# A change to a kernel

A Trainium2 kernel in raw Bass. Each change is traced through the code before it is run; then its result is given, and at the end why.

## The inputs

From the reference program:

~~~python
kernel_name = 'mk_adaln_ffn_d1_seqx_r2_a35757'
_drawn_inputs = setup_inputs
def setup_inputs(seed: int=0):
    np.random.seed(seed)
    _w = jnp.asarray
    def _rec_inputs():
        import jax
        import jax.numpy as jnp
        _rk = jax.random.key(seed)
        x = 0.5 + 0.2887 * jax.random.normal(jax.random.fold_in(_rk, 1), (8, 1024, 512), jnp.float32)
        _lenS = 1024 - jax.random.randint(jax.random.fold_in(_rk, 7), (8,), 0, max(1, 1024 // 4) + 1, jnp.int32)
        _lenS2 = 1024 - jax.random.randint(jax.random.fold_in(_rk, 8), (8,), 0, max(1, 1024 // 4) + 1, jnp.int32)
        condB_zX = jax.random.uniform(jax.random.fold_in(_rk, 11), (8,), jnp.float32, 0.0, 0.983423)
        condB_zY = jax.random.uniform(jax.random.fold_in(_rk, 12), (8,), jnp.float32, 0.0, 0.979075)
        condB_zR = jax.random.uniform(jax.random.fold_in(_rk, 13), (8,), jnp.float32, 0.0, 0.9968)
        return (x, condB_zX, condB_zY, condB_zR)
    x, condB_zX, condB_zY, condB_zR = _rec_inputs()
    def _L0_cond_setup():
        import jax, jax.numpy as jnp
        import numpy as np
        key = jax.random.key(seed)
        k1, k2, k3, k4 = jax.random.split(key, 4)
        B, H, W = (64, 512, 512)
        return {'y': jax.random.uniform(k1, (B, H, W), dtype=jnp.float32), 'zX': jax.random.uniform(k2, (B, 1), dtype=jnp.float32), 'zY': jax.random.uniform(k3, (B, 1), dtype=jnp.float32), 'zR': jax.random.uniform(k4, (B, 1), dtype=jnp.float32), 'dx': 1, 'dy': 1}
    _L0_cond_all = _L0_cond_setup()
    _L0_cond_in = {k: v for k, v in _L0_cond_all.items() if k in ()}
    del _L0_cond_all
    def _L0_ffn_setup():
        import jax, jax.numpy as jnp
        import numpy as np
        LORA_DIM = 16
        LORA_TOKEN_INDEX = 1
        B, S, D, H = (4, 1024, 512, 2048)
        key = jax.random.key(seed)
        ks = jax.random.split(key, 6)
        x = jax.random.normal(ks[0], (B, S, D), dtype=jnp.float32)
        W1 = jax.random.normal(ks[1], (H, D), dtype=jnp.float32) * 0.02
        b1 = jnp.zeros((H,), dtype=jnp.float32)
        W2 = jax.random.normal(ks[2], (D, H), dtype=jnp.float32) * 0.02
        b2 = jnp.zeros((D,), dtype=jnp.float32)
        scale = jnp.asarray(0.001, dtype=jnp.float32)
        return {'x': x, 'W1': W1, 'b1': b1, 'W2': W2, 'b2': b2, 'scale': scale}
    _L0_ffn_all = _L0_ffn_setup()
    _L0_ffn_in = {k: v for k, v in _L0_ffn_all.items() if k in ('W1', 'b1', 'W2', 'b2', 'scale')}
    del _L0_ffn_all
    return {'x': x, 'condB_zX': condB_zX, 'condB_zY': condB_zY, 'condB_zR': condB_zR, 'L0_ffn_W1': _L0_ffn_in['W1'], 'L0_ffn_b1': _L0_ffn_in['b1'], 'L0_ffn_W2': _L0_ffn_in['W2'], 'L0_ffn_b2': _L0_ffn_in['b2'], 'L0_ffn_scale': _L0_ffn_in['scale']}
def setup_inputs(seed=0):
    import zlib
    import numpy as np
    out = dict(_drawn_inputs(seed))
    spreads = {'L0_ffn_b1': (0.0, 0.1), 'L0_ffn_b2': (0.0, 0.1)}
    factors = {'condB_zR': 3.461}
    for name, (base, spread) in spreads.items():
        noise = np.random.default_rng([zlib.crc32(name.encode()), seed]).standard_normal(out[name].shape)
        drawn = base * np.exp(spread * noise) if base else spread * noise
        out[name] = jnp.asarray(drawn.astype(out[name].dtype))
    for name, factor in factors.items():
        out[name] = (out[name] * factor).astype(out[name].dtype)
    return out
~~~

## The kernel

This version passes the check below. Parts that the changes do not touch are left out, as marked.

~~~python
import concourse.bass as bass
from concourse import mybir
from contextlib import ExitStack
def adaln_ffn_kernel(nc: bass.Bass, xT, xs, x, xn, pk, w1, w2, b2, out):
    f32 = mybir.dt.float32
    f32r = mybir.dt.float32r
    ALU = mybir.AluOpType
    ACT = mybir.ActivationFunctionType
    B, S, D = 8, 1024, 512
    NK, NI = 16, 8
    EP = nc.dram_tensor("ep_scratch", (B * 8, D), f32, kind="Internal").ap()
    UV = nc.dram_tensor("uv_scratch", (NI, 2, 128, 512), f32, kind="Internal").ap()
    TD = nc.dram_tensor("td_scratch", (NI, 128, 512), f32, kind="Internal").ap()
    ctx = ExitStack()
    with ctx:
        def sb(name, shape, dt=f32):
            return ctx.enter_context(nc.sbuf_tensor(name, shape, dt))
        def sems(names):
            return [ctx.enter_context(nc.semaphore(n)) for n in names.split()]
        with ExitStack() as early:
            x0 = early.enter_context(nc.sbuf_tensor("x0", [128, 8, 1024], f32))
            DG = early.enter_context(nc.sbuf_tensor("DG", [128, 4, 128], f32))
            wz = early.enter_context(nc.sbuf_tensor("wz", [128, 256], mybir.dt.bfloat16))
            ON = early.enter_context(nc.sbuf_tensor("ON", [128, 128], f32))
            DE = early.enter_context(nc.sbuf_tensor("DE", [128, 3, 4, 128], f32))
            SA = early.enter_context(nc.sbuf_tensor("SA", [128, 4, 16], f32))
            tb0 = early.enter_context(nc.sbuf_tensor("tb0", [128, 4, 16], f32))
            s0 = early.enter_context(nc.sbuf_tensor("s0", [128, 5, 2, 512], f32))
# ... lines 29 to 38 left out
        y1 = sb("y1", [128, 4, 512])
        y2 = sb("y2", [128, 4, 512])
        SS = sb("SS", [128, 2, 512])
        X = sb("X", [128, 6, 130])
# ... lines 43 to 49 left out
        PK = sb("PK", [128, 160])
        XS = sb("XS", [128, 6, 18])
        SC = sb("SC", [128, 2, 4, 8])
# ... lines 53 to 55 left out
        po = [ctx.enter_context(nc.psum_tensor(f"po{t}", [128, 512], f32)) for t in range(4)]
        ph = [ctx.enter_context(nc.psum_tensor(f"ph{t}", [128, 512], f32)) for t in range(4)]
# ... lines 58 to 71 left out
        s_w1lB, s_w1lT, s_w1lQ, s_top0, s_top1, s_top3 = sems("s_w1lB s_w1lT s_w1lQ s_top0 s_top1 s_top3")
        s_w2f, s_w2h, s_w2l, s_ev, s_scal, s_sc = sems("s_w2f s_w2h s_w2l s_ev s_scal s_sc")
        s_sq, s_md, s_mt, s_mul, s_fin, s_tile = sems("s_sq s_md s_mt s_mul s_fin s_tile")
        s_S1, s_S2, s_S3, s_S4 = sems("s_S1 s_S2 s_S3 s_S4")
        s_sd, s_st = sems("s_sd1 s_sd2"), sems("s_st1 s_st2")
        s_yh = sems(" ".join(f"s_yh{s}" for s in range(7)))
# ... lines 78 to 81 left out
        d_e1, d_e2, d_td, d_us, d_vs, d_xr, d_xa = sems("d_e1 d_e2 d_td d_us d_vs d_xr d_xa")
        d_x = sems(" ".join(f"d_x{n}" for n in range(9)))
        d_r, d_q, d_w = sems("d_r0 d_r1"), sems("d_q0 d_q1"), sems("d_w0 d_w1 d_w2 d_w3")
        d_U, d_V, d_o = sems("d_U0 d_U1"), sems("d_V0 d_V1"), sems("d_o0 d_o1 d_o2 d_o3")
        def pairs(b, i):
            return 8 * b + i + 1
        def strassen(b, i):
            return 8 * (b - 1) + i + 1
        def summed(b, i):
            return 8 * b + i - 1
        def quads(b, i):
            return 8 * b + i - 1
        def parts(b, s):
            return b + 1 if s in (0, 1, 5, 6) else b
        def steps(b, h, i):
            return 16 * b + 8 * h + i + 1
        def late(b, h, i, t=0):
            return 22 * b + 11 * h + i + t + 1
        def tiles2(b, n):
            return 16 * b + n + 1
        def slot2(b, n):
            return n % 4 if b == 0 and n < 12 else n % 2
        def before2(b, n):
            if b:
                return (b, n - 2) if n > 1 else (b - 1, n + 14)
            return b, n - 4 if n < 14 else n - 2
        def w2s_at(b, n):
            k = slot2(b, n)
            return W2s[:, k, :] if k < 2 else SS[:, k - 2, :]
        def loads(b, n):
            if b:
                return 16 * (8 * b + n // 2 - 2)
            return 16 * (n // 4 + 1 if n < 14 else 5)
        def evs(b, h, t):
            return 8 * b + 4 * h + t + 1
        def half_of(b, i):
            return 16 * (4 * (b - 1) + i // 2 + 1)
        def added(b, i):
            return 16 * (4 * b + i // 2)
        def at_sum(b, n):
            return 8 * b + n - 2
        def at_mul(b, n):
            return 8 * b + n
        def at_fin(b, n):
            return 8 * b + n - 2
        def at_tile(b, n):
            return 8 * b + n + 1
        Xs = [x0[:, n, 0:780].rearrange("p (r s) -> p r s", r=6) for n in range(8)] + [X[:, :, :]]
        def four(a):
            return a.rearrange("p (c s) -> p c s", c=4)
        def flat(a):
            return a.rearrange("p a q -> p (a q)")
        def ytile(n):
            return (y1, y2)[n // 4][:, :, 128 * (n % 4):128 * (n % 4) + 128]
        def x_at(b, n):
            x_ = Xs[8 if b else n]
            return [x_[:, r:r + 4, c:c + 128] for r, c in ((1, 1), (0, 1), (2, 1), (1, 0), (1, 2))]
        def sums_at(b, n):
            pair = SS if b else s0[:, n - 1 if n < 4 else n - 3, :, :]
            return four(pair[:, 0, :]), four(pair[:, 1, :])
        def x_done(b, n):
            return (d_x[8], 16 * (8 * b + n - 7)) if b else (d_x[n], 16)
# ... lines 144 to 146 left out
        def yh_at(s):
            return yh0[:, s, :, :] if s < 5 else yh1[:, s - 5, :, :]
        def yl_at(s):
            return yl0[:, s, :, :] if s < 5 else yl1[:, s - 5, :, :]
        def pair_at(b, h, i):
            return (i + 6) % 8 if (b, h) == (0, 1) else i
        def tile_of(b, h, i, lt):
            return 2 * pair_at(b, h, i) + (1 - h if lt == 0 else h)
        def second(i):
            return (0, 0) if i == 0 else (1, 0 if i % 2 else 2)
        def raw_at(i):
            return UVs[:, 2 * (i % 2):2 * (i % 2) + 2, :] if i in (2, 3, 6, 7) else R1[:, i % 2, :, :]
        def four_blocks(i):
            r = raw_at(i)
            return r.rearrange("p h (a q) -> p (h a) q", a=2) if i in (2, 3, 6, 7) else r
        def rows2(b, j):
            return EB2[:, :, :] if b or j in (0, 3) else Ts[:, 2 * j - 2:2 * j, :].rearrange("p a (c q) -> p (a c) q", c=2)
        def rows2_done(b, j):
            if b:
                return d_e2, 16 * (4 * b + j - 2)
            return ((s_rows2, 1), (d_f1, 16), (d_f2, 16), (d_e2, 16))[j]
        def bank_of(b, h, i, lt):
            if h == 0:
                return ph[i % 2 if lt else 2 + i % 2]
            return ph[i % 4 if lt else (i + 2) % 4]
        block = ctx.enter_context(nc.Block())
        @block.sync
        def _(e):
            def load_X(b, n):
                if (b, n) > (1, 0):
                    pb, pn = (b, n - 1) if n else (b - 1, 7)
                    e.wait_ge(s_mul, at_mul(pb, pn))
                    e.wait_ge(s_mt, at_sum(pb, pn))
                e.dma_start(X[:, :, :].rearrange("p r s -> p (r s)"), xT[b, n]).then_inc(d_x[8], 16)
            def load_x0(n):
                e.dma_start(Xs[n].rearrange("p r s -> p (r s)"), xT[0, n]).then_inc(d_x[n], 16)
            def load_EB1(b, i):
                if (b, i) == (0, 4):
                    e.wait_ge(d_ep, 16)
                else:
                    pb, pi = (b, i - 1) if i else (b - 1, 7)
                    e.wait_ge(s_outer, summed(pb, pi))
                r = 8 * b + i // 2
                e.dma_start(EB1[:, :], EP[r:r + 1, 256 * (i % 2):256 * (i % 2) + 256].broadcast_to([128, 256])).then_inc(d_e1, 16)
            def load_EB2(b, j):
                if b == 0 and j < 3:
                    e.wait_ge(d_ep, 16)
                elif b == 0:
                    e.wait_ge(s_w2f, 4)
                else:
                    pb, pn = (b, 4 * j - 1) if j else (b - 1, 15)
                    e.wait_ge(s_w2f, tiles2(pb, pn))
                e.dma_start(rows2(b, j), bass.AP(EP.tensor, (8 * b + 4) * D + 128 * j,
                                                 [[0, 128], [D, 4], [1, 128]])).then_inc(rows2_done(b, j)[0], 16)
            def load_W2(b, n):
                if b == 0 and n in (2, 3):
                    e.wait_ge(d_ep, 16)
                elif b or n > 3:
                    e.wait_ge(s_w2l, tiles2(*before2(b, n)))
                e.dma_start(w2s_at(b, n), w2[n ^ 1]).then_inc(d_w[slot2(b, n)], 16)
            def store_T(b, i):
                e.wait_ge(s_top3, strassen(b, i))
                e.dma_start(TD[i].rearrange("p (a q) -> p a q", a=2), Ts[:, 2:4, :]).then_inc(d_td, 16)
            def store_U(b, i):
                e.wait_ge(s_cpU, strassen(b, i))
                e.dma_start(UV[i, 0], UVs[:, 1, :]).then_inc(d_us, 16)
            def store_V(b, i):
                e.wait_ge(s_cpV, strassen(b, i))
                e.dma_start(UV[i, 1], UVs[:, 2, :]).then_inc(d_vs, 16)
            def load_U(b, i):
                e.wait_ge(d_us, 16 * strassen(b, i))
                if i < 2:
                    e.wait_ge(d_us, 16 * strassen(b, 7))
                    e.wait_ge(d_vs, 16 * strassen(b, 7))
                else:
                    e.wait_ge(s_c21, strassen(b, i - 2))
                e.dma_start(UVs[:, 1 + i % 2, :], UV[i, 0]).then_inc(d_U[i % 2], 16)
            def load_V(b, i):
                e.wait_ge(d_vs, 16 * strassen(b, i))
                if i == 0:
                    e.wait_ge(s_c11, strassen(b, 7))
                elif i > 1:
                    e.wait_ge(s_c22, strassen(b, i - 2))
                elif b > 1:
                    e.wait_ge(s_c22, strassen(b - 1, 7))
                e.dma_start(UVs[:, 3 * (i % 2), :], UV[i, 1]).then_inc(d_V[i % 2], 16)
            def keep_W1(i):
                e.wait_ge(d_r[i % 2], added(0, i))
                e.dma_start(UV[i].rearrange("h p q -> p h q"),
                            R1[:, i % 2, :, :].rearrange("p (h a) q -> p h (a q)", h=2)).then_inc(d_keep[i % 2], 16)
            def load_W1(i):
                q = pair_at(0, 1, i)
                e.wait_ge(d_keep[q % 2], 16 * (q // 2))
                if i < 6:
                    e.wait_ge(s_w1lB, 2 + i)
                    dst = raw_at(i).rearrange("p (h a) q -> p h (a q)", h=2)
                else:
                    e.wait_ge(s_w1lQ, quads(0, i - 4))
                    dst = raw_at(i)
                e.dma_start(dst, UV[q].rearrange("h p q -> p h q")).then_inc(d_back[i % 2], 16)
            def load_Q(b, i):
                e.wait_ge(d_td, 16 * strassen(b, i))
                if i > 1:
                    e.wait_ge(s_w1lQ, quads(b, i - 2))
                else:
                    e.wait_ge(s_w1lT, strassen(b, 7))
                s = i % 2
                e.dma_start(R1[:, 1, 2 * s:2 * s + 2, :], TD[i].rearrange("p (a q) -> p a q", a=2)).then_inc(d_q[s], 16)
            def load_xr(b, h):
                for t in range(4):
                    if b or h:
                        e.wait_ge(d_o[t], 16 * (2 * b + h))
                nb = b + h
                if nb == 0:
                    e.wait_ge(s_ep, 1)
                elif nb < B:
                    e.wait_ge(s_yl[2], nb)
                e.dma_start(xr[:, :, :], bass.AP(x.tensor, (b * S + 512 * h) * D,
                                                 [[D, 128], [128 * D, 4], [1, D]])).then_inc(d_xr, 16)
            def store_out(b, h, t):
                e.wait_ge(s_ev, evs(b, h, t))
                e.dma_start(out[b, 512 * h + 128 * t:512 * h + 128 * t + 128, :], xr[:, t, :]).then_inc(d_o[t], 16)
            def load_XS(b):
                if b:
                    e.wait_ge(s_scal, b)
                e.dma_start(XS[:, :, :].rearrange("p r s -> p (r s)"), xs[b]).then_inc(d_xs, 16)
            e.dma_start(PK[:, :], pk).then_inc(d_pk, 16)
            load_x0(1)
            load_x0(3)
            for i in range(2):
                e.dma_start(UVs[:, 2 * i:2 * i + 2, :].rearrange("p h q -> p (h q)"), w1[i]).then_inc(d_raw[i], 16)
            load_W2(0, 0)
            load_W2(0, 1)
            for n in (5, 6, 7):
                load_x0(n)
            e.wait_ge(s_ep, 1)
            e.dma_start(EP.rearrange("r (h q) -> (r h) q", h=2), even).then_inc(d_ep, 16)
            load_EB1(0, 4)
            load_W2(0, 2)
            load_W2(0, 3)
            load_EB2(0, 1)
            load_W2(0, 4)
            load_W2(0, 5)
            keep_W1(2)
            keep_W1(3)
            load_W2(0, 6)
            load_EB2(0, 2)
            load_EB2(0, 3)
            load_W2(0, 7)
            load_EB1(0, 5)
            load_W2(0, 8)
            keep_W1(4)
            load_W2(0, 9)
            load_EB1(0, 6)
            load_W2(0, 10)
            load_W2(0, 11)
            keep_W1(5)
            load_X(1, 0)
            load_XS(1)
            load_EB1(0, 7)
            load_W2(0, 12)
            load_W2(0, 13)
            load_xr(0, 0)
            load_W1(4)
            load_W2(0, 14)
            load_W2(0, 15)
            load_W1(5)
            load_X(1, 1)
            load_X(1, 2)
            load_W2(1, 0)
            load_W2(1, 1)
            load_EB2(1, 0)
            load_X(1, 3)
# ... lines 320 to 327 left out
            load_X(1, 7)
            load_W2(1, 2)
            load_EB1(1, 1)
            load_W2(1, 3)
            load_xr(0, 1)
            load_X(2, 0)
            load_EB2(1, 1)
            load_W2(1, 4)
            load_EB1(1, 2)
            store_T(1, 0)
            load_X(2, 1)
            load_X(2, 2)
            for b in range(1, B):
                for i in range(NI):
# ... lines 342 to 344 left out
                    if i < 6:
                        load_W2(b, 2 * i + 5)
                    if i == 1:
                        store_out(b - 1, 1, 2)
# ... lines 349 to 361 left out
                    if i < 5:
                        load_W2(b, 2 * i + 6)
                        if i % 2:
                            load_EB2(b, (i + 3) // 2)
# ... lines 366 to 381 left out
                if b + 1 < B:
                    load_W2(b + 1, 0)
                    if b + 2 < B:
                        load_X(b + 2, 0)
# ... lines 386 to 390 left out
                if b + 1 < B:
                    load_EB1(b + 1, 0)
                    load_W2(b + 1, 1)
                load_U(b, 4)
                load_Q(b, 6)
                load_V(b, 5)
                if b + 1 < B:
                    load_W2(b + 1, 2)
                    if b + 2 < B:
                        load_X(b + 2, 1)
# ... lines 401 to 403 left out
                if b + 1 < B:
                    load_EB1(b + 1, 1)
                    load_W2(b + 1, 3)
                load_U(b, 6)
                load_V(b, 7)
                load_U(b, 7)
                if b + 1 < B:
                    store_T(b + 1, 0)
                    load_EB1(b + 1, 2)
                    load_W2(b + 1, 4)
                    load_EB2(b + 1, 1)
                    if b + 2 < B:
                        load_X(b + 2, 2)
            for t in range(4):
                store_out(B - 1, 1, t)
            for t in range(4):
                e.wait_ge(d_o[t], 16 * 2 * B)
        @block.gpsimd
        def _(e):
            def diagonal(a, v):
                return e.affine_select(DG[:, a, :], v.broadcast_to([128, 128]), [[-1, 128]],
                                       ALU.is_equal, 0.0, base=0, channel_multiplier=1)
            def side(b, n):
                mid, up, down, left, right = x_at(b, n)
                st, sd = sums_at(b, n)
                e.wait_ge(*x_done(b, n))
                pb, pn = (b, n - 1) if n else (b - 1, 7)
                e.wait_ge(s_tile, at_tile(pb, pn))
                if (b, n) == (1, 0):
                    e.wait_ge(s_w2l, tiles2(0, 11))
                e.tensor_tensor(sd, up, down, ALU.add).then_inc(s_md, 1)
            def token(b, n):
                mid, up, down, left, right = x_at(b, n)
                st, sd = sums_at(b, n)
                e.tensor_tensor(st, left, right, ALU.add).then_inc(s_mt, 1)
            def add_W1(b, i):
                f = i % 2
                e.wait_ge(s_outer, summed(b, i))
                e.dma_start(flat(R1[:, f, :, :]), w1[i], accum_op=ALU.add).then_inc(d_r[f], 16)
            def top0(b, i):
                f = i % 2
                if (b, i) > (1, 0):
                    pb, pi = (b, i - 1) if i else (b - 1, 7)
                    e.wait_ge(d_td, 16 * strassen(pb, pi))
                    e.wait_ge(s_w1lT, strassen(pb, pi))
                e.wait_ge(d_r[f], added(b, i))
                e.tensor_tensor(Ts[:, 0:4:2, :], R1[:, f, 0:1, :].broadcast_to([128, 2, 256]), R1[:, f, 1:3, :],
                                ALU.subtract).then_inc(s_top0, 1)
            def top1(b, i):
                e.wait_ge(s_top0, strassen(b, i))
                e.tensor_tensor(Ts[:, 1, :], Ts[:, 0, :], R1[:, i % 2, 2, :], ALU.subtract).then_inc(s_top1, 1)
            def top3(b, i):
                e.wait_ge(s_top1, strassen(b, i))
                e.tensor_tensor(Ts[:, 3, :], Ts[:, 1, :], R1[:, i % 2, 3, :], ALU.add).then_inc(s_top3, 1)
            def add_b2(b, h):
                e.wait_ge(d_xr, 16 * (2 * b + h + 1))
                e.dma_start(xr[:, :, :], bass.AP(b2.tensor, 0, [[0, 128], [0, 4], [1, D]]),
                            accum_op=ALU.add).then_inc(d_xa, 16)
# ... lines 462 to 488 left out
            for b in range(1, B):
                for i in range(7):
# ... lines 491 to 494 left out
                    top3(b, i + 1)
                    if b + 1 < B and i < 6:
                        side(b + 1, i + 2)
                        token(b + 1, i + 2)
# ... lines 499 to 514 left out
        def _(e):
            def raw0():
                mid, up, down, left, right = x_at(0, 0)
                e.wait_ge(d_x[0], 16)
                for d, k, src in ((1, 1, left), (1, 1, right), (0, 2, up), (0, 2, down), (3, 3, mid)):
                    e.wait_ge(s_dg, k)
                    mm = e.matmul(four(po[0][:, :]), DG[:, d, :], src, start=src is left, stop=src is mid)
                return mm
            def tokens0(n):
                e.wait_ge(s_st[n - 1], 1)
                e.matmul(four(po[n][:, :]), DG[:, 1, :], sums_at(0, n)[0], start=True, stop=False)
            def channels0(n):
                e.wait_ge(s_sd[n - 1], 1)
                return e.matmul(four(po[n][:, :]), DG[:, 0, :], sums_at(0, n)[1], start=False, stop=True)
            def even_row(j):
                for c in range(4):
                    e.wait_ge(s_de, 4 * j + c + 1)
                    mm = e.matmul((ph[1], ph[3], po[3])[j][:, 128 * c:128 * c + 128], ON[:, :], DE[:, j, c, :], start=True, stop=True)
                mm.then_inc(s_row, 1)
            def full(bank, blk, part, s, first):
                raw = UVs[:, 0:2, :].rearrange("p h (a q) -> p (h a) q", a=2)
                for c in range(2):
                    mm = e.matmul(bank[:, 256 * s:256 * s + 256], raw[:, blk, 128 * c:128 * c + 128],
                                  part[:, c, 256 * s:256 * s + 256], start=first and c == 0, stop=not first and c == 1)
                return mm
            def product(bank, f, blk, s, first):
                yh, yl, q = (yh0, yl0, s) if s < 5 else (yh1, yl1, s - 5)
                for c in range(2):
                    wc = slice(128 * c, 128 * c + 128)
                    e.matmul(bank[:, :], W1h[:, f, blk, wc], yh[:, q, c, :], start=first and c == 0, stop=False,
                             skip_group_check=not first)
                    e.matmul(bank[:, :], W1h[:, f, blk, wc], yl[:, q, c, :], start=False, stop=False,
                             skip_group_check=not first)
                    mm = e.matmul(bank[:, :], W1l[:, f, blk, wc], yh[:, q, c, :], start=False, stop=c == 1,
                                  skip_group_check=not first)
                return mm
            def term(bank, w, blk, part, s, first, last):
                for c in range(2):
                    mm = e.matmul(bank[:, :], w[:, 1, blk, 128 * c:128 * c + 128], part[:, s, c, :],
                                  start=first and c == 0, stop=last and c == 1)
                return mm
            def layer2(t, b, h, i, lt):
                k, st = tile_of(b, h, i, lt), slice(128 * t, 128 * t + 128)
                e.matmul(po[t][:, :], gh[:, lt, st], W2h[:, k, :], start=i == 0 and lt == 0, stop=False)
                e.matmul(po[t][:, :], gh[:, lt, st], W2l[:, k, :], start=False, stop=False)
                return e.matmul(po[t][:, :], gl[:, lt, st], W2h[:, k, :], start=False, stop=i == NI - 1 and lt == 1)
            def layer2_early(b, h, i, t):
                if t == 0:
                    if (b, h) == (0, 0):
                        e.wait_ge(s_w2l, tiles2(0, 2 * i))
                    e.wait_ge(s_glE, steps(b, h, i))
                if i == 0 and (b, h) > (0, 0):
                    pb, phalf = (b, 0) if h else (b - 1, 1)
                    e.wait_ge(s_ev, evs(pb, phalf, t))
                mm = layer2(t, b, h, i, 0)
                if t == 3:
                    mm.then_inc(s_l2E, 1)
            def layer2_late(b, h, i):
                if (b, h) == (0, 0):
                    e.wait_ge(s_w2l, tiles2(0, 2 * i + 1))
                e.wait_ge(s_glL, steps(b, h, i))
                for t in range(4):
                    mm = layer2(t, b, h, i, 1)
                    if i == NI - 1 or t == 3:
                        mm.then_inc(s_l2L, 1)
            e.wait_ge(s_wz, 1)
# ... lines 581 to 613 left out
            for bank, lt, done in ((ph[3], 1, s_plain), (ph[1], 0, s_p3)):
                for s in range(2):
                    mm = term(bank, W1h, 2 * s + lt, yl0, s, False, s == 1)
                mm.then_inc(done, 1)
            for src, w, ready in ((gh, W2h, s_w2h), (gl, W2h, s_glE), (gh, W2l, s_w2l)):
                e.wait_ge(ready, 1)
                if ready is s_w2h:
                    e.wait_ge(s_rows2, 1)
                for t in range(4):
                    mm = e.matmul(po[t][:, :], src[:, 0, 128 * t:128 * t + 128], w[:, 1, :], start=w is W2h and src is gh,
                                  stop=False)
            mm.then_inc(s_l2E, 1)
# ... lines 626 to 637 left out
            for b in range(B):
                for i in range(NI if b else 0):
                    f = i % 2
                    X_, Y_ = ph[f], ph[2 + f]
# ... lines 642 to 693 left out
                        e.wait_ge(s_yl[6], b + 1)
                    e.wait_ge(s_c22, strassen(b, i))
                    product(ph[i % 4], f, o + 1, 6, False).then_inc(s_p4, 1)
                    layer2_late(*past)
                    past = (b, 1, i)
            for t in range(4):
                layer2_early(*past, t)
            layer2_late(*past)
        @block.scalar
        def _(e):
            def square(n):
                mid = x_at(0, n)[0]
                e.wait_ge(*x_done(0, n))
                e.activation(ytile(n), mid, ACT.Square).then_inc(s_sq, 1)
            def scaled(b, n):
                mid = x_at(b, n)[0]
                if (b, n) == (0, 1):
                    e.wait_ge(s_zc, 4)
                elif (b, n) == (2, 0):
                    e.wait_ge(s_S3, 1)
                    e.wait_ge(s_yl[4], 1)
                e.wait_ge(*x_done(b, n))
                e.activation(ytile(n), mid, ACT.Identity, bias=zc[:, 1, b:b + 1],
                             scale=zc[:, 0, b:b + 1]).then_inc(s_sq, 1)
            def part_h(b, s):
                src = parts_of[s]
                if s < 2:
                    e.wait_ge(s_tile, at_tile(b, 3))
                elif s == 2:
                    e.wait_ge(s_S1, b)
                elif s == 3:
                    e.wait_ge(s_S2, b)
                elif s == 4:
                    e.wait_ge(s_S4, b)
                elif s == 5 and b:
                    if b > 1:
                        e.wait_ge(s_p7, strassen(b - 1, 7))
                    else:
                        e.wait_ge(s_p4, 8)
                    e.wait_ge(s_S3, b)
                elif b == 0:
                    e.wait_ge(s_tile, 8)
                e.activation(yh_at(s), src, ACT.Copy).then_inc(s_yh[s], 1)
            def outer(b, i):
                f, j = i % 2, i // 2
                row = EB1[:, :]
                if b == 0 and i < 4:
                    row = ph[3][:, 256 * f:256 * f + 256]
                    e.wait_ge(s_row, 2)
                    e.wait_ge(s_scal, 1)
                else:
                    if b == 0:
                        e.wait_ge(s_w1lB, i - 2)
                        e.wait_ge(d_keep[f], 16 * (i // 2 - 1))
                    elif b == 1 and i < 2:
                        e.wait_ge(s_w1lQ, quads(0, 4 + i))
                    elif i == 1:
                        e.wait_ge(s_w1lQ, quads(b - 1, 7))
                    e.wait_ge(d_e1, 16 * (summed(b, i) - 2))
# ... lines 753 to 758 left out
            def w1h_plain(i):
                if i == 1:
                    e.wait_ge(s_fold1, 2)
                    raw = UVs[:, 2:4, :].rearrange("p h (a q) -> p (h a) q", a=2)
                else:
                    e.wait_ge(d_r[i % 2], added(0, i))
                    raw = R1[:, i % 2, :, :]
                    if i > 2:
                        e.wait_ge(s_p3, i - 1)
                e.activation(W1h[:, i % 2, 0:4, :], raw, ACT.Copy).then_inc(s_w1hB, 1)
            def w1hB(b, i):
                f = i % 2
                e.wait_ge(d_r[f], added(b, i))
                e.activation(W1h[:, f, 0:3, :], R1[:, f, 1:4, :], ACT.Copy).then_inc(s_w1hB, 1)
            def w1hT(b, i):
                e.wait_ge(s_top3, strassen(b, i))
                e.activation(W1h[:, i % 2, 3:5, :], Ts[:, 0:2, :], ACT.Copy).then_inc(s_w1hT, 1)
            def w1hQ(b, i):
# ... lines 777 to 784 left out
                if i == 1:
                    e.wait_ge(s_p3, pairs(b, 7))
                elif i > 2:
                    e.wait_ge(s_p4, pairs(b, i - 2))
                e.wait_ge(d_q[s], half_of(b, i))
                e.activation(W1h[:, f, o:o + 2, :], R1[:, 1, 2 * s:2 * s + 2, :], ACT.Copy).then_inc(s_w1hQ, 1)
            def w2h(b, n):
                e.wait_ge(s_w2f, tiles2(b, n))
                e.activation(W2h[:, n ^ 1, :], w2s_at(b, n), ACT.Copy).then_inc(s_w2h, 1)
            def cpP(b, i):
                e.wait_ge(s_p1, strassen(b, i))
                e.activation(UVs[:, 0, :], ph[i % 2][:, :], ACT.Copy).then_inc(s_cpP, 1)
            def cpU(b, i):
                if i:
                    e.wait_ge(d_us, 16 * strassen(b, i - 1))
                e.wait_ge(s_p6, strassen(b, i))
                e.activation(UVs[:, 1, :], ph[i % 2][:, :], ACT.Copy).then_inc(s_cpU, 1)
            def cpV(b, i):
                if i:
                    e.wait_ge(d_vs, 16 * strassen(b, i - 1))
                e.wait_ge(s_p5, strassen(b, i))
                e.activation(UVs[:, 2, :], ph[i % 2][:, :], ACT.Copy).then_inc(s_cpV, 1)
            def gelu_E(b, h, i):
                bank, k = bank_of(b, h, i, 0), tile_of(b, h, i, 0)
                if b == 0:
                    e.wait_ge(s_plain, 8 * h + i + 1)
                elif h == 0:
                    e.wait_ge(s_c11, strassen(b, i))
                else:
                    e.wait_ge(s_c22, strassen(b, i))
                e.activation(bank[:, :], bank[:, :], ACT.Gelu, bias=b1t[:, k:k + 1]).then_inc(s_actE, 1)
            def gelu_L(b, h, i):
                bank, k = bank_of(b, h, i, 1), tile_of(b, h, i, 1)
                if h == 0:
                    e.wait_ge(s_p3, pairs(b, i))
                elif b == 0:
                    e.wait_ge(s_p4, i + 1)
                else:
                    e.wait_ge(s_c21, strassen(b, i))
                e.activation(bank[:, :], bank[:, :], ACT.Gelu, bias=b1t[:, k:k + 1]).then_inc(s_actL, 1)
            def ghE(b, h, i):
                if h or b == 0 and i:
                    pb, p_h, pi = (b, h, i - 1) if i else (b, 0, 7)
                    e.wait_ge(s_l2E, steps(pb, p_h, pi))
                e.wait_ge(s_actE, steps(b, h, i))
                e.activation(gh[:, 0, :], bank_of(b, h, i, 0)[:, :], ACT.Copy).then_inc(s_ghE, 1)
            def ghL(b, h, i):
                if h or b == 0 and i:
                    pb, p_h, pi, t = (b, h, i - 1, 0) if i else (b, 0, 7, 3)
                    e.wait_ge(s_l2L, late(pb, p_h, pi, t))
                e.wait_ge(s_actL, steps(b, h, i))
                e.activation(gh[:, 1, :], bank_of(b, h, i, 1)[:, :], ACT.Copy).then_inc(s_ghL, 1)
            def load_x0(n):
                e.dma_start(Xs[n].rearrange("p r s -> p (r s)"), xT[0, n]).then_inc(d_x[n], 16)
            def diagonals(j):
                e.wait_ge(s_sel, 1)
                e.wait_ge(s_sc, 6)
                for c in range(4):
                    v = SA[:, c, 2 * j:2 * j + 1] if j < 2 else SA[:, 0, 8 + 2 * c:9 + 2 * c]
                    e.activation(DE[:, j, c, :], DG[:, 2, :], ACT.Copy, scale=v).then_inc(s_de, 1)
# ... lines 845 to 1045 left out
        def _(e):
# ... lines 1047 to 1066 left out
            def tokens0(n):
                mid, up, down, left, right = x_at(0, n)
                e.wait_ge(d_x[n], 16)
                e.tensor_tensor(sums_at(0, n)[0], left, right, ALU.add).then_inc(s_st[n - 1], 1)
            def channels0(n):
                mid, up, down, left, right = x_at(0, n)
                e.wait_ge(d_x[n], 16)
                e.tensor_tensor(sums_at(0, n)[1], up, down, ALU.add).then_inc(s_sd[n - 1], 1)
            def sums0(n):
                mid, up, down, left, right = x_at(0, n)
                st, sd = sums_at(0, n)
                e.wait_ge(d_x[n], 16)
                if n == 4:
                    e.wait_ge(s_sten, 3)
                e.tensor_tensor(sd, up, down, ALU.add).then_inc(s_md, 1)
                e.tensor_tensor(st, left, right, ALU.add).then_inc(s_mt, 1)
            def tile0(n):
                e.wait_ge(s_sten, n + 1)
                if n == 0:
                    e.wait_ge(s_sq, 1)
                    e.scalar_tensor_tensor(ytile(n), ytile(n), zc[:, 0, 0:1], four(po[n][:, :]),
                                           ALU.mult, ALU.add).then_inc(s_tile, 1)
                else:
                    e.wait_ge(s_mul, at_mul(0, n))
                    e.tensor_tensor(ytile(n), ytile(n), four(po[n][:, :]), ALU.add).then_inc(s_tile, 1)
            def fold_W1(i):
                raw = UVs[:, 2 * i:2 * i + 2, :].rearrange("p h (a q) -> p (h a) q", a=2)
                e.wait_ge(d_raw[i], 16)
                e.wait_ge(s_row, 1)
                for cd in range(4):
                    h, c = divmod(cd, 2)
                    blk = raw[:, 2 * h:2 * h + 2, 128 * c:128 * c + 128]
                    m = e.scalar_tensor_tensor(blk, ph[1][:, 256 * i:256 * i + 256].rearrange("p (a q) -> p a q", a=2),
                                               SC[:, 0, cd, 0:1], blk, ALU.mult, ALU.add)
                m.then_inc(s_fold1, 1)
            def natural():
                e.wait_ge(d_N, 16)
                e.tensor_tensor(nA, nA, nC, ALU.add).then_inc(s_na, 1)
                e.tensor_tensor(nB, nM[:, 0:256], nM[:, 256:512], ALU.add).then_inc(s_nb, 1)
                e.wait_ge(s_nw, 1)
                e.tensor_tensor(nW, nW, nM[:, 128:384], ALU.mult).then_inc(s_nm, 1)
                e.wait_ge(s_na, 1)
                e.wait_ge(s_nm, 1)
                e.scalar_tensor_tensor(nW, nA, zt[:, 8, 1:2], nW, ALU.mult, ALU.add).then_inc(s_nm, 1)
                e.wait_ge(s_nb, 1)
                e.wait_ge(s_nm, 2)
                e.scalar_tensor_tensor(even, nB, zt[:, 8, 0:1], nW, ALU.mult, ALU.add).then_inc(s_ep, 1)
            def w1l_plain(i):
                raw = UVs[:, 2:4, :].rearrange("p h (a q) -> p (h a) q", a=2) if i == 1 else R1[:, i % 2, :, :]
                e.wait_ge(s_w1hB, i)
                e.tensor_tensor(W1l[:, i % 2, 0:4, :], raw, W1h[:, i % 2, 0:4, :].bitcast(f32),
                                ALU.subtract).then_inc(s_w1lB, 1)
            def mul(b, n):
                e.wait_ge(s_sq, at_tile(b, n))
                e.tensor_tensor(ytile(n), ytile(n), x_at(b, n)[0], ALU.mult).then_inc(s_mul, 1)
            def fin(b, n):
                e.wait_ge(s_mul, at_mul(b, n))
                e.wait_ge(s_md, at_sum(b, n))
                e.scalar_tensor_tensor(ytile(n), sums_at(b, n)[1], zt[:, b, 0:1], ytile(n),
                                       ALU.mult, ALU.add).then_inc(s_fin, 1)
            def tile(b, n):
                e.wait_ge(s_fin, at_fin(b, n))
                e.wait_ge(s_mt, at_sum(b, n))
                e.scalar_tensor_tensor(ytile(n), sums_at(b, n)[0], zt[:, b, 1:2], ytile(n),
                                       ALU.mult, ALU.add).then_inc(s_tile, 1)
            def part_l(b, s):
                src = parts_of[s]
                e.wait_ge(s_yh[s], parts(b, s))
                e.tensor_tensor(yl_at(s), src, yh_at(s).bitcast(f32), ALU.subtract).then_inc(s_yl[s], 1)
            def sum1(b):
                e.wait_ge(s_tile, 8 * b + 8)
                for t in range(2):
                    e.wait_ge(d_o[t], 16 * (2 * b - 1))
                e.tensor_tensor(S1, A21, A22, ALU.add).then_inc(s_S1, 1)
            def sum2(b):
                e.wait_ge(s_S1, b)
                e.tensor_tensor(A11, A11, S1, ALU.subtract).then_inc(s_S2, 1)
            def sum3(b):
                e.wait_ge(s_S2, b)
                e.scalar_tensor_tensor(A21, A11, -1.0, A22, ALU.mult, ALU.subtract).then_inc(s_S3, 1)
            def sum4(b):
                e.wait_ge(s_S2, b)
                e.tensor_tensor(A12, A12, A11, ALU.add).then_inc(s_S4, 1)
            def fold(b, n, a0, a1):
                ck = (n ^ 1) % 4
                if a0 == 0:
                    if n % 4 == 0:
                        e.wait_ge(*rows2_done(b, n // 4))
                    e.wait_ge(d_w[slot2(b, n)], loads(b, n))
                for a in range(a0, a1):
                    w = w2s_at(b, n)[:, 128 * a:128 * a + 128]
                    m = e.scalar_tensor_tensor(w, rows2(b, n // 4)[:, a, :], SC[:, b % 2, ck, 4 + a:5 + a], w,
                                               ALU.mult, ALU.add)
                if a1 == 4:
                    m.then_inc(s_w2f, 1)
            def w2l(b, n):
                k = n ^ 1
                e.wait_ge(s_w2h, tiles2(b, n))
                e.tensor_tensor(W2l[:, k, :], w2s_at(b, n), W2h[:, k, :].bitcast(f32), ALU.subtract).then_inc(s_w2l, 1)
            def w1lB(b, i):
                f = i % 2
                e.wait_ge(s_w1hB, 8 * b + i)
                e.tensor_tensor(W1l[:, f, 0:3, :], R1[:, f, 1:4, :], W1h[:, f, 0:3, :].bitcast(f32),
                                ALU.subtract).then_inc(s_w1lB, 1)
            def w1lT(b, i):
                f = i % 2
                e.wait_ge(s_w1hT, strassen(b, i))
                e.tensor_tensor(W1l[:, f, 3:5, :], Ts[:, 0:2, :], W1h[:, f, 3:5, :].bitcast(f32),
                                ALU.subtract).then_inc(s_w1lT, 1)
            def w1lQ(b, i):
                e.wait_ge(s_w1hQ, quads(b, i))
                s, w = i % 2, 2
                if b == 0:
                    e.tensor_tensor(W1l[:, s, 0:4, :], four_blocks(i), W1h[:, s, 0:4, :].bitcast(f32),
                                    ALU.subtract).then_inc(s_w1lQ, 1)
                    return
                f, o = second(i)
                e.tensor_tensor(W1l[:, f, o:o + w, :], R1[:, 1, 2 * s:2 * s + w, :], W1h[:, f, o:o + w, :].bitcast(f32),
                                ALU.subtract).then_inc(s_w1lQ, 1)
            def c11(b, i):
                e.wait_ge(s_cpP, strassen(b, i))
                e.wait_ge(s_p2, strassen(b, i))
                Y_ = ph[2 + i % 2]
                e.tensor_tensor(Y_[:, :], Y_[:, :], UVs[:, 0, :], ALU.add).then_inc(s_c11, 1)
            def c22(b, i):
                e.wait_ge(d_V[i % 2], half_of(b, i))
                e.wait_ge(s_p7, strassen(b, i))
                e.tensor_tensor(ph[(i + 2) % 4][:, :], ph[i % 4][:, :], UVs[:, 3 * (i % 2), :], ALU.add).then_inc(s_c22, 1)
            def c21(b, i):
                e.wait_ge(d_U[i % 2], half_of(b, i))
                e.wait_ge(s_p4, pairs(b, i))
                Z_ = ph[i % 4]
                e.tensor_tensor(Z_[:, :], Z_[:, :], UVs[:, 1 + i % 2, :], ALU.add).then_inc(s_c21, 1)
            def glE(b, h, i):
                e.wait_ge(s_ghE, steps(b, h, i))
                e.tensor_tensor(gl[:, 0, :], bank_of(b, h, i, 0)[:, :], gh[:, 0, :].bitcast(f32),
                                ALU.subtract).then_inc(s_glE, 1)
            def glL(b, h, i):
                e.wait_ge(s_ghL, steps(b, h, i))
                e.tensor_tensor(gl[:, 1, :], bank_of(b, h, i, 1)[:, :], gh[:, 1, :].bitcast(f32),
                                ALU.subtract).then_inc(s_glL, 1)
            def ev(b, h, t):
                if t == 0:
                    e.wait_ge(d_xa, 16 * (2 * b + h + 1))
                e.wait_ge(s_l2L, late(b, h, 7, t))
                e.tensor_tensor(xr[:, t, :], po[t][:, :], xr[:, t, :], ALU.add).then_inc(s_ev, 1)
# ... lines 1213 to 1291 left out
            for i in range(1, 7):
# ... lines 1293 to 1302 left out
                if i == 2:
                    part_l(1, 0)
                    fold(1, 0, 0, 4)
                elif i == 3:
                    part_l(1, 1)
                    fold(1, 1, 0, 4)
                elif i == 4:
                    w2l(1, 0)
                    w2l(1, 1)
                elif i == 5:
                    sum2(1)
                    fold(1, 2, 0, 4)
                    part_l(1, 2)
                    fold(1, 3, 0, 4)
                    w2l(1, 2)
                elif i == 6:
                    w2l(1, 3)
                    sum4(1)
                    part_l(1, 3)
                    sum3(1)
                    part_l(1, 4)
            glL(0, 1, 6)
# ... lines 1325 to 1336 left out
            for b in range(1, B):
                nxt = b + 1 < B
                nxt2 = b + 2 < B
                for i in range(6):
                    if i == 0 and b > 1:
                        c21(b - 1, 7)
                        part_l(b, 5)
                        glL(b - 1, 1, 7)
                    elif i:
                        if nxt:
                            tile(b + 1, i + 1)
                        glL(b, 0, i - 1)
# ... lines 1349 to 1358 left out
                    fold(b, 2 * i + 5, 0, 1)
                    if nxt:
                        mul(b + 1, i + 2)
                    fold(b, 2 * i + 5, 1, 4)
# ... lines 1363 to 1369 left out
                    if i == 0:
                        ev(b - 1, 1, 2)
                    if nxt:
                        fin(b + 1, i + 2)
                    if i == 0:
                        ev(b - 1, 1, 3)
                if nxt:
                    tile(b + 1, 7)
                glL(b, 0, 5)
# ... lines 1379 to 1384 left out
                w1lQ(b, 0)
                if nxt:
                    part_l(b + 1, 0)
                    scalars(b + 1)
                glE(b, 0, 7)
                if nxt:
                    part_l(b + 1, 1)
                w1lQ(b, 1)
# ... lines 1393 to 1403 left out
                glE(b, 1, 1)
                if nxt:
                    sum1(b + 1)
                c21(b, 1)
                w1lQ(b, 3)
                c22(b, 2)
                glL(b, 1, 1)
                if nxt:
                    sum2(b + 1)
                    part_l(b + 1, 2)
                glE(b, 1, 2)
                c21(b, 2)
                w1lQ(b, 4)
                c22(b, 3)
                glL(b, 1, 2)
                if nxt:
                    sum4(b + 1)
                    fold(b + 1, 0, 0, 3)
                    part_l(b + 1, 4)
                glE(b, 1, 3)
                if nxt:
                    fold(b + 1, 0, 3, 4)
                    part_l(b + 1, 3)
                for i in range(4, NI):
                    c21(b, i - 1)
                    if i == 4 and nxt:
                        sum3(b + 1)
                    if i < 7:
                        w1lQ(b, i + 1)
                    elif nxt:
                        w1lB(b + 1, 0)
                    c22(b, i)
                    glL(b, 1, i - 1)
                    if i in (5, 7) and nxt2:
                        fin(b + 2, (i - 5) // 2)
                    if nxt:
                        w2l(b + 1, i - 4)
                        if i < 7:
                            fold(b + 1, i - 3, 0, 3)
                        else:
                            w1lT(b + 1, 0)
                    if i in (5, 7) and nxt2:
                        tile(b + 2, (i - 5) // 2)
                    glE(b, 1, i)
                    if nxt and i < 7:
                        fold(b + 1, i - 3, 3, 4)
                    if i in (4, 6) and nxt2:
                        mul(b + 2, (i - 4) // 2)
            c21(B - 1, 7)
            glL(B - 1, 1, 7)
            for t in range(4):
                ev(B - 1, 1, t)
_INS = ["xT", "xs", "x", "xn", "pk", "w1", "w2", "b2"]
def kernel(x, condB_zX, condB_zY, condB_zR, L0_ffn_W1, L0_ffn_b1, L0_ffn_W2, L0_ffn_b2, L0_ffn_scale):
# ... lines 1458 to 1485 left out
    for name in _INS:
        a = _np.ascontiguousarray(data[name])
        arrays[f"in_{name}_dram"] = a
        args.append(nc.dram_tensor(f"in_{name}_dram", a.shape, _mybir.dt.from_np(a.dtype), kind="ExternalInput").ap())
    args.append(nc.dram_tensor("out_0_dram", (8, 1024, 512), _mybir.dt.float32, kind="ExternalOutput").ap())
# ... lines 1491 to 1494 left out
~~~

## The check

Each version is built for the chip and then run in the instruction-level simulator with its race detector on. The run must end, and the outputs must be finite and agree with the reference within bounds. A version can fail by a data race, a semaphore race, a deadlock, NaN or inf, wrong values, a read of memory that it has not written, or a refusal by the build. The simulator fills memory that was never written with NaN and refuses most reads of bytes that still belong to an earlier tile.

## Change 1, to the kernel above

~~~diff
--- before.py
+++ after.py
@@ -100,18 +100,18 @@
         def tiles2(b, n):
             return 16 * b + n + 1
         def slot2(b, n):
-            return n % 4 if b == 0 and n < 12 else n % 2
+            return (n + 2) % 4 if b == 0 and 2 <= n < 10 else n % 2
         def before2(b, n):
             if b:
                 return (b, n - 2) if n > 1 else (b - 1, n + 14)
-            return b, n - 4 if n < 14 else n - 2
+            return b, n - 4 if 6 <= n < 12 else n - 2
         def w2s_at(b, n):
             k = slot2(b, n)
             return W2s[:, k, :] if k < 2 else SS[:, k - 2, :]
         def loads(b, n):
             if b:
-                return 16 * (8 * b + n // 2 - 2)
-            return 16 * (n // 4 + 1 if n < 14 else 5)
+                return 16 * (8 * b + n // 2 - 1)
+            return 16 * (1, 2, 1, 3, 2, 4, 5, 6)[n // 2]
         def evs(b, h, t):
             return 8 * b + 4 * h + t + 1
         def half_of(b, i):
@@ -199,9 +199,9 @@
                 e.dma_start(rows2(b, j), bass.AP(EP.tensor, (8 * b + 4) * D + 128 * j,
                                                  [[0, 128], [D, 4], [1, 128]])).then_inc(rows2_done(b, j)[0], 16)
             def load_W2(b, n):
-                if b == 0 and n in (2, 3):
+                if b == 0 and n in (4, 5):
                     e.wait_ge(d_ep, 16)
-                elif b or n > 3:
+                elif b or n > 1:
                     e.wait_ge(s_w2l, tiles2(*before2(b, n)))
                 e.dma_start(w2s_at(b, n), w2[n ^ 1]).then_inc(d_w[slot2(b, n)], 16)
             def store_T(b, i):
@@ -279,16 +279,16 @@
             load_W2(0, 1)
             for n in (5, 6, 7):
                 load_x0(n)
+            keep_W1(2)
+            load_W2(0, 2)
+            load_W2(0, 3)
+            keep_W1(3)
             e.wait_ge(s_ep, 1)
             e.dma_start(EP.rearrange("r (h q) -> (r h) q", h=2), even).then_inc(d_ep, 16)
             load_EB1(0, 4)
-            load_W2(0, 2)
-            load_W2(0, 3)
+            load_W2(0, 4)
             load_EB2(0, 1)
-            load_W2(0, 4)
             load_W2(0, 5)
-            keep_W1(2)
-            keep_W1(3)
             load_W2(0, 6)
             load_EB2(0, 2)
             load_EB2(0, 3)
@@ -430,7 +430,7 @@
                 pb, pn = (b, n - 1) if n else (b - 1, 7)
                 e.wait_ge(s_tile, at_tile(pb, pn))
                 if (b, n) == (1, 0):
-                    e.wait_ge(s_w2l, tiles2(0, 11))
+                    e.wait_ge(s_w2l, tiles2(0, 9))
                 e.tensor_tensor(sd, up, down, ALU.add).then_inc(s_md, 1)
             def token(b, n):
                 mid, up, down, left, right = x_at(b, n)
@@ -712,6 +712,8 @@
                 elif (b, n) == (2, 0):
                     e.wait_ge(s_S3, 1)
                     e.wait_ge(s_yl[4], 1)
+                elif n == 0 and b > 2:
+                    e.wait_ge(s_S3, b - 1)
                 e.wait_ge(*x_done(b, n))
                 e.activation(ytile(n), mid, ACT.Identity, bias=zc[:, 1, b:b + 1],
                              scale=zc[:, 0, b:b + 1]).then_inc(s_sq, 1)
@@ -1426,13 +1428,13 @@
                     part_l(b + 1, 3)
                 for i in range(4, NI):
                     c21(b, i - 1)
-                    if i == 4 and nxt:
-                        sum3(b + 1)
                     if i < 7:
                         w1lQ(b, i + 1)
                     elif nxt:
                         w1lB(b + 1, 0)
                     c22(b, i)
+                    if i == 4 and nxt:
+                        sum3(b + 1)
                     glL(b, 1, i - 1)
                     if i in (5, 7) and nxt2:
                         fin(b + 2, (i - 5) // 2)
~~~

### Trace

1. Hunks in order.
 a. `slot2`: new slots for batch 0 over W2s[0], W2s[1], SS[0], SS[1]; `before2`: new predecessors; `loads`: new `d_w` targets.
 b. `load_W2`: the `d_ep` wait moves from n=2,3 to n=4,5, and n=2,3 now wait on `s_w2l`.
 c. Sync prologue: `keep_W1(2)`, `load_W2(0, 2)`, `load_W2(0, 3)` and `keep_W1(3)` go before the EP store; `load_W2(0, 4)` follows `load_EB1(0, 4)`.
 d. `side(1, 0)`: `s_w2l` target 12 becomes 10.
 e. `scaled(b, 0)`, b>2: new wait `s_S3 >= b-1`.
 f. Vector: `sum3(b + 1)` goes after `c22(b, 4)`.

2. Slots by hand, batch 0. n=0,1 give 0,1. For 2..9, `(n + 2) % 4` gives 0,1,2,3,0,1,2,3. For 10..15, 0,1,0,1,0,1. So slot 0 holds 0,2,6,10,12,14; slot 1 holds 1,3,7,11,13,15; slot 2 holds 4,8; slot 3 holds 5,9. `before2` yields 2→0, 3→1, 6→2, 7→3, 8→4, 9→5, 10→6, 11→7, 12→10, 13→11, 14→12, 15→13. Each is the true previous holder of its slot.

3. `loads`: the tuple (1,2,1,3,2,4,5,6) by n//2 gives n=0:16, 2:32, 4:16, 6:48, 8:32, 10:64, 12:80, 14:96. Slot 0 is loaded for 0,2,6,10,12,14, which are its 1st to 6th loads; slot 2 for 4 and 8, its 1st and 2nd. Batch 1, n=0: 16*(8+0-1)=112, the 7th. Batch 2, n=0: 16*15=240, after 6+8 loads. The shift from -2 to -1 matches six loads instead of five. The targets are exact.

4. Can two loads on one `d_w` be in flight together? The Trainium skill's page DMA: Bandwidth & Descriptors warns that two DMAs in flight sharing a semaphore can satisfy a wait early. `load_W2(0, 2)` waits `s_w2l >= 1`; w2l(0,0) waits `s_w2h`, which waits `s_w2f`, whose fold waited `d_w[0] >= 16`. Each reuse follows that chain, so only one load per slot is in flight. This also closes WAR: `w2h` and `w2l` are the last readers of the slot, and both precede the increment, provided w2l runs in order of n, as the counts already assume.

5. SS aliasing: why do 4 and 5 need `d_ep`? They are now the first users of SS, and they carry the wait that 2 and 3 carried when those were first. Tiles 2 and 3 land in W2s, which tiles 0 and 1 filled before EP with no such wait. The definitions of `even` and its neighbours are left out, so what lies under SS is not seen; the guard follows SS either way.

6. `side(1, 0)` writes SS[1] and `token(1, 0)` then SS[0]. The last W2 tiles in SS are 8 and 9; `tiles2(0, 9)` = 10 covers both. Target 12 is no longer needed, since 10 and 11 sit in W2s.

7. Does the sync prologue cycle? Before the EP store the queue now waits `d_r[0] >= 16`, `s_w2l >= 1`, `s_w2l >= 2`, `d_r[1] >= 16`. `d_r` comes from `add_W1` after outer(0,2) and outer(0,3); both take their row from `ph[3]`, on `s_row` and `s_scal`, with no `d_e1`. w2l(0,0) and w2l(0,1) need tiles 0,1 and `rows2_done(0, 0)` = `s_rows2`, not `d_ep`.

8. Could scalar order put outer(0,4), which needs `d_ep` through `load_EB1(0, 4)`, ahead of `w2h(0, 1)`? outer(0,4) waits `d_keep[0] >= 16`, that is `keep_W1(2)`. In the passing code that store stood behind `load_W2(0, 5)`, which waited `s_w2l >= 2`. So w2l(0,1) was already complete before outer(0,4) could run, and such an order would already have hung. Keep 3 is no obstacle either: outer(0,3) waits for nothing that follows it on sync among the printed lines.

9. Could the vector run fold(0,2) before w2l(0,0), or fold(0,3) before w2l(0,1)? The old code had loads 2,3 independent of w2l; now that order would hang. The batch 0 vector order (lines 1213 to 1291) is left out. An indirect sign: the tensor prologue reads W2l[:,1], which w2l(0,0) writes, after waiting `s_glE >= 1` and otherwise only `s_w2h`; that needs w2l(0,0) ahead of glE(0,0,0) on the vector. Tile 2 serves step 1 only, so a later fold is natural. The risk remains open but small.

10. Loads 12 and 13 now wait `s_w2l` 11 and 12, formerly 9 and 10. Between them and the later sync entries stand `load_xr(0, 0)` and `load_W1(4)`. w2l(0,10) and w2l(0,11) serve step 5 of the first half; they need loads 10, 11 and the EB2(0,2) and EB2(0,3) rows, issued far earlier. `load_W1(4)` feeds the second half. A hang would come of fold(0,12) ahead of w2l(0,10), or fold(0,13) ahead of w2l(0,11), on the left-out vector lines. Later batches already run at depth two, for instance in `fold(b, 2 * i + 5, 0, 1)`.

11. EB2 rows: fold(0,4) needs `load_EB2(0, 1)`, issued right after load 4 and waiting only `d_ep`. Load 6 waits w2l(0,2), count 3, with tile 2 loaded well before and rows from j=0. Load 7, behind `load_EB2(0, 3)` waiting `s_w2f >= 4`, needs folds 0..3, whose loads precede it. No loop appears here.

12. `sum3` move. `sum3(b)` waits `s_S2 >= b` and increments `s_S3` to b; it reads A11 and A22 and rewrites A21. Between old and new place stand `w1lQ(b, 5)` and `c22(b, 4)`, which touch R1, W1h, W1l, `ph` and UVs. Its reader `part_h(b, 5)` waits `s_S3 >= b`, so delay is safe for it.

13. Does `scaled(b+2, 0)` overwrite `ytile(0)` before `sum3(b+1)` has read? With b'=b+2 the new wait is `s_S3 >= b'-1` = b+1, exactly the increment of sum3(b+1): b'=3 waits 2, b'=7 waits 6. (2,0) keeps its own wait of 1. Later tiles n follow on the ScalarE FIFO, and `mul(b+2, 0)` waits on `s_sq`, which `scaled(b+2, 0)` raises behind that wait.

14. Could that wait hang? It would if scaled(b+2,0) stood before w1hQ(b,5) on scalar, since w1lQ(b,5) now precedes sum3. The scalar main loop is left out. The passing code had no S3 wait in scaled for b>2, so scaled likely followed a scalar instruction that waited on a vector result issued after sum3; gelu_E(b,1,4) on `s_c22` is a printed candidate. sum3 now directly follows that c22, so such a wait clears promptly.

15. Weighing. Every count, slot and reuse wait closes on printed lines. The riskiest new access is `load_W2(0, 2)` overwriting W2s slot 0 ahead of the EP store; `e.wait_ge(s_w2l, tiles2(*before2(b, n)))` closes it as data, leaving a possible hang only through the unseen vector order. The forecast is a pass, with deadlock the next most likely outcome.

Verdict before the run: it passes the check (chance of passing: 77 in 100).

### Result

The version passed the check. It also gave the right result on a Trainium2 chip.

## Why change 1 passed

A near version failed with a data race:

~~~text
RaceCondition: Single-core race (core 0)
WRITE(y1) without proper synchronization with prior op READ(y1) which is DVE instruction #427, but this WRITE is only synchronized with DVE instructions through #426.
Prior Instruction I-12964 : DVE TensorScalarPtr wait:S[s_S2]>=2 out=[dt.float32@y2_set:[[2048, 128], [1, 1024]]] in=[dt.float32@y1_set:[[2048, 128], [1, 1024]], -1, dt.float32@y2_set+1024:[[2048, 128], [1, 1024]]] op0=AluOpType.mult reverse0=False op1=AluOpType.subtract reverse1=False apply_transpose=False is_tensor_scalar_addr=False is_scalar_tensor_tensor=True is_tensor_tensor_scan=False negate_second_output=False  update:S[s_S3]++1
[cut]
~~~

From that version to this one:

~~~diff
--- before.py
+++ after.py
@@ -713,4 +713,6 @@
                     e.wait_ge(s_S3, 1)
                     e.wait_ge(s_yl[4], 1)
+                elif n == 0 and b > 2:
+                    e.wait_ge(s_S3, b - 1)
                 e.wait_ge(*x_done(b, n))
                 e.activation(ytile(n), mid, ACT.Identity, bias=zc[:, 1, b:b + 1],
~~~

The weakest place is the moved `sum3(b + 1)`. It reads `y1` from element 0 for 1024 elements and `y2` from 1024. `scaled(b + 2, 0)` on ScalarE later overwrites `ytile(0)`, columns 0 to 127 of all four blocks of `y1`.

The near version lacks only `elif n == 0 and b > 2:` and `e.wait_ge(s_S3, b - 1)`. Its message names the reader: the instruction waiting `s_S2` >= 2 and incrementing `s_S3`, which is `sum3(2)`. The writer is not printed; it is likely `scaled(3, 0)`. The write was ordered only through DVE #426, while the read is #427. In the new order `c22(1, 4)` stands right before `sum3(2)`, so #426 is likely that `c22`.

In the kernel before the change `sum3(b + 1)` stood before `c22(b, 4)`, so a ScalarE chain that had seen the later result had also seen `sum3`; which chain is left out. With the line added, `scaled(3, 0)` waits for `s_S3` >= 2, the value `sum3(2)` itself sets, and `scaled(7, 0)` for 6.

The deciding rule is the message's: the overwrite must be ordered after the read itself, not after an earlier instruction of that engine. The slot, predecessor and `d_w` counts also agree.

The trace in hindsight. The forecast was right. Step 13 decided it by matching `s_S3` >= b' - 1 with the increment of `sum3`; step 15 ranked `load_W2(0, 2)` as riskiest, while the near run broke at `y1`.

Step 9 is false in "otherwise only `s_w2h`": that loop also waits `s_rows2` >= 1 and, right before it reads `W2l`, `s_w2l` >= 1. So its inference is false too: that read does not need `w2l(0, 0)` ahead of `glE(0, 0, 0)` on the vector. "Tile 2 serves step 1 only" holds for the first half alone, since `pair_at(0, 1, 3)` = 1 brings the tile back in the second. Step 10 is false in "the EB2(0,2) and EB2(0,3) rows": tiles 10 and 11 have `n // 4` = 2, so EB2(0,2) alone. None of these alters the outcome.

Steps 5, 9, 10 and 14 rested on left-out lines. The pass settles the hangs feared in 9, 10 and 14 and the SS doubt of 5. Step 14's guess of `c22` fits #426.

To carry over. When a read moves later on its engine, check whether the overwriting engine's wait was on an instruction that formerly followed the read and now precedes it; if so, a wait that covers the read is needed, such as one on the read's own increment.
